# A change to a kernel

A Trainium2 kernel in raw Bass. Each change is traced through the code before it is run; then its result is given, and at the end why.

## The inputs

The reference program's inputs, by name, type and shape:

~~~text
x: float32 [16, 224, 512]
ctx_1024: float32 [16, 750, 512]
L0_attn_wq: float32 [512, 512]
L0_attn_aq: float32 [16, 512]
L0_attn_bq: float32 [512, 16]
L0_attn_wk: float32 [512, 512]
L0_attn_ak: float32 [16, 512]
L0_attn_bk: float32 [512, 16]
L0_attn_wv: float32 [512, 512]
L0_attn_av: float32 [16, 512]
L0_attn_bv: float32 [512, 16]
L0_attn_wo: float32 [512, 512]
L0_attn_ao: float32 [16, 512]
L0_attn_bo: float32 [512, 16]
L0_xattn_sa_wq: float32 [512, 512]
L0_xattn_sa_bq: float32 [512]
L0_xattn_sa_wk: float32 [512, 512]
L0_xattn_sa_bk: float32 [512]
L0_xattn_sa_wv: float32 [512, 512]
L0_xattn_sa_bv: float32 [512]
L0_xattn_ln1_g: float32 [512]
L0_xattn_ln1_b: float32 [512]
L0_xattn_ca_wq: float32 [512, 512]
L0_xattn_ca_bq: float32 [512]
L0_xattn_ca_wk: float32 [512, 512]
L0_xattn_ca_bk: float32 [512]
L0_xattn_ca_wv: float32 [512, 512]
L0_xattn_ca_bv: float32 [512]
L0_xattn_ln2_g: float32 [512]
L0_xattn_ln2_b: float32 [512]
L0_xattn_fc1_w: float32 [512, 2048]
L0_xattn_fc1_b: float32 [2048]
L0_xattn_fc2_w: float32 [2048, 512]
L0_xattn_fc2_b: float32 [512]
L0_xattn_ln3_g: float32 [512]
L0_xattn_ln3_b: float32 [512]
L0_ffn_w1: float32 [2048, 512]
L0_ffn_b1: float32 [2048]
L0_ffn_w2: float32 [512, 2048]
L0_ffn_b2: float32 [512]
~~~

## The kernel

This version passes the check below. Parts that the changes do not touch are left out, as marked.

~~~python
from contextlib import ExitStack
import math
import concourse.bass as bass
from concourse import mybir
ALU = mybir.AluOpType
ACT = mybir.ActivationFunctionType
AX = mybir.AxisListType
F32 = mybir.dt.float32
F16 = mybir.dt.float16
BF16 = mybir.dt.bfloat16
P = 128
D = 512
DC = D // P
T = 224
HD = 32
GH = P // HD
G = D // P
TILES = (0, T - P)
S_X, S_WEIGHT = 4.0, 16.0
S_STACK = S_X * S_WEIGHT
S_ACT = 16.0
# ... lines 22 to 24 left out
S_QK = S_STACK * S_STACK
ROOT = math.sqrt(HD)
EXP_SCALE = 1.0 / (S_QK * ROOT)
# ... lines 28 to 31 left out
VW = 2 * HD + 1
ST_RING = 3
FF = 2048
# ... lines 35 to 49 stand in the diff
                 "S2 k0a splitc0 E1 S3 k0b norm S4 V0 q k1a M0 k1b V1 M1 spill S5 apply x0 x1 stack V2 V3 V4 M2 "
                 "S6 S7 V5 row v0a M3 S8 E0 v0b M4 S9 V6 V7 V8 S10 M5 S11 v1 M6 loadc0 S0 V9 V10 V11 M7 S1",
                 "E1 q M0 S2 S3 V0 c0 splitc1 k0a M1 S4 c1 k0b k1a M2 S5 V1 k1b row V2 S6 V3 M3 V4 S7 S8 v0a V5 M4 E0 "
                 "S9 v0b V6 M5 S10 spill S11 V7 v1 V8 M6 S0 V9 stack loadc1 V10 S1 V11 M7",
                 "E1 S2 S3 q V0 c2 V1 row V2 splitc2 c3 M0 S4 k1a M1 loadc2 S5 k1b M2 S6 S7 V3 V4 V5 k0a E0 M3 S8 k0b "
# ... lines 55 to 81 left out
def wait(eng, sem, value):
    if not isinstance(value, int) or value > 0:
        eng.wait_ge(sem, value)
def wait_apart(eng, sem, value, passed):
    wait(eng, sem, value)
# ... lines 87 to 137 left out
class Preparation:
    def __init__(self, sem, small, pieces, memory, sums):
        self.pieces, self.sums_at = pieces, sums
        self.loaded, self.stored = [sem("loaded0"), sem("loaded1")], [sem("stored0"), sem("stored1")]
        self.scaled, self.done, self.summed = sem("scaled"), sem("done"), sem("summed")
        self.sums_stored, self.sums_in, self.mean_step = sem("sums_stored"), sem("sums_in"), sem("mean_step")
        self.rows = memory[:, 0:2048].rearrange("p (s n) -> p s n", s=2)
# ... lines 145 to 147 left out
        self.loads, self.stores = {0: [], 1: []}, {0: [], 1: []}
# ... lines 149 to 199 left out
    def vector(self, dve, m):
# ... lines 201 to 203 left out
        if self.pieces[k][0] == "sum":
            column = self.pieces[k][2]
            dve.wait_ge(self.loaded[k % 2], self.loads[k % 2][k // 2] + 16)
# ... lines 207 to 217 left out
    def gpsimd(self, pool, m):
        k = m - 1
        if not 0 <= k < len(self.pieces) or self.pieces[k][0] in ("sum", "mean"):
            return
        place = k % 2
        rows, steps = self.rows[:, place, :], 2 * (self.worked(k)[1] - 1)
        pool.wait_ge(self.loaded[place], self.loads[place][k // 2] + 16)
        wait(pool, self.stored[place], self.stores[place][k // 2])
        if self.pieces[k][0] == "split":
            pool.tensor_scalar(rows, rows, self.pieces[k][4], 1.0, ALU.mult, ALU.mult).then_inc(self.scaled, 1)
            pool.wait_ge(self.scaled, steps + 1)
            pool.tensor_scalar(self.hi[:, place, :], rows, 1.0, 1.0, ALU.mult, ALU.mult).then_inc(self.scaled, 1)
            pool.wait_ge(self.scaled, steps + 2)
            pool.tensor_tensor(self.lo[:, place, :], rows, self.hi[:, place, :], ALU.subtract).then_inc(self.done, 1)
        else:
            which = self.pieces[k][2]
            pool.wait_ge(self.mean_step, 3)
            pool.tensor_scalar(rows, rows, self.inverse[:, which:which + 1], MAGIC, ALU.mult, ALU.add
                               ).then_inc(self.scaled, 1)
            pool.wait_ge(self.scaled, steps + 1)
            pool.tensor_scalar(rows, rows, -MAGIC, 1.0, ALU.add, ALU.mult).then_inc(self.scaled, 1)
            pool.wait_ge(self.scaled, steps + 2)
            pool.tensor_scalar(self.hi[:, place, :], rows, 1.0, -1.0, ALU.min, ALU.max
                               ).then_inc(self.done, 1)
class Memory:
    def __init__(self, nc, st):
        def sb(name, shape, dt=F32):
            return st.enter_context(nc.sbuf_tensor(f"at_{name}", shape, dt))
        self.sb = sb
# ... lines 247 to 257 left out
        self.x_parts = early[0:T // 2, 3072:4096].bitcast(F16).rearrange("p (t i d) -> p t i d", i=2, t=2)
        self.c_parts = prep[:, 0:3072].bitcast(F16).rearrange("p (c i d) -> p c i d", i=2, d=D)
# ... lines 260 to 270 left out
        def stack(flat, keys):
# ... lines 272 to 276 left out
        self.cross_stacks = [stack(flat, 6 * KC_CROSS) for flat in (
            first[:, 6144:8092].bitcast(F16), second[:, 3008:4956].bitcast(F16),
            stacks[:, 3896:7792], stacks[:, 0:3896])]
        self.cross_values = [value(flat, KC_CROSS, 6) for flat in (
# ... lines 281 to 286 stand in the diff
        self.o_sum = sb("o_sum", [P, 2, GH, HD])
        self.rden = sb("rden", [P, 2, 2, GH])
        self.o = self.o_flat[:, :].rearrange("p (b t d) -> p b t d", b=2, t=2)
        self.yn_flat = sb("yn", [P, 2 * D])
        self.z, self.yn, self.y = sb("z", [P, 2, D]), self.yn_flat[:, :].rearrange("p (t d) -> p t d", t=2), sb("y", [P, 2, D])
# ... lines 292 to 297 left out
        self.v_bias, self.gain, self.shift = sb("v_bias", [P, D]), sb("gain", [P, D]), sb("shift", [P, D])
# ... lines 299 to 322 left out
        layer, last = self.jobs[self.number[job] - 2]
        return layer.released(*last)
class Signals:
    def __init__(self, sem):
        self.x_rows_in = [sem("x_rows_in0"), sem("x_rows_in1")]
# ... lines 328 to 330 left out
        self.stacked = [sem("stacked0"), sem("stacked1")]
        self.mrow_in = [sem("mrow_in0"), sem("mrow_in1")]
# ... lines 333 to 338 stand in the diff
        self.ve_done, self.rstd_done = sem("ve_done"), sem("rstd_done")
        self.yn_done, self.stored = sem("yn_done"), sem("stored")
# ... lines 341 to 343 left out
        self.c_rows_in = [sem(f"c_rows_in{n}") for n in range(3)]
        self.x_hi_done, self.x_split, self.c_hi_done, self.c_split = (
            sem("x_hi_done"), sem("x_split"), sem("c_hi_done"), sem("c_split"))
        self.slots_set, self.rows_clear = sem("slots_set"), sem("rows_clear")
        self.xt_in, self.ct_in = [sem("xt_in0"), sem("xt_in1")], [sem("ct_in0"), sem("ct_in1")]
        self.b_cols_in, self.b_cols_done = sem("b_cols_in"), sem("b_cols_done")
class Attention:
    STACK_DMAS = 4
    def __init__(self, nc, signals, index, tag, mem, jobs, x_in, kv_in, x_out, w, biases, norm, before):
        self.index, self.tag, self.mem, self.jobs, self.before = index, tag, mem, jobs, before
        self.x_in, self.kv_in, self.x_out, self.w, self.biases, self.norm = x_in, kv_in, x_out, w, biases, norm
        self.NB = x_in.shape[0]
        self.b0, self.b_end = index * self.NB, (index + 1) * self.NB
        self.cross, self.causal = kv_in is not None, before is None
# ... lines 358 to 360 left out
        self.KC = self.KT // self.NCH
        self.QTILES = (2 if self.cross else 1) * GH
        self.PAIRS = self.NCH // 2 * GH
# ... lines 364 to 367 left out
        self.tile0, self.pair0 = (0, 0) if before is None else (before.tile_end, before.pair_end)
        self.tile_end = self.tile0 + G * self.NB * self.QTILES
        self.pair_end = self.pair0 + G * self.NB * self.PAIRS
        sb = mem.sb
        self.mx, self.mrow = mem.mx[1 if self.cross else 0], mem.mrow
        self.stats, self.mv, self.ve, self.rstd = mem.stats, mem.mv, mem.ve, mem.rstd
        self.spill = nc.dram_tensor(f"{tag}_spill", [2, P, 2 * T + 2 * self.KT], F16).ap()
        s = signals
        if biases is not None:
            self.b_cols, self.b_cols_done = sb(f"{tag}_b_cols", [P, 2, G]), s.b_cols_done
        self.x_rows_in, self.x_res_in, self.spilled, self.stacked, self.mrow_in = (
            s.x_rows_in, s.x_res_in, s.spilled, s.stacked, s.mrow_in)
# ... lines 380 to 385 stand in the diff
        self.w_in, self.z_done, self.res_done = s.w_in, s.z_done, s.res_done
        self.yg_done, self.y_done, self.v_bias_in, self.gain_in = s.yg_done, s.y_done, s.v_bias_in, s.gain_in
        self.c_rows_in, self.slots_set, self.rows_clear = s.c_rows_in, s.slots_set, s.rows_clear
        self.xt_in, self.ct_in = s.xt_in, s.ct_in
        self.x_hi_done, self.x_split, self.c_hi_done, self.c_split = s.x_hi_done, s.x_split, s.c_hi_done, s.c_split
# ... lines 391 to 405 left out
        if kind in self.ALL_JOBS and n != "first half":
            self.jobs.add(self, (kind, b, g), not self.by_scalar(kind), kind not in self.UNSPLIT_JOBS)
    def halves_of(self, kind, b, g):
        if kind in self.HALVED:
# ... lines 410 to 415 left out
        for kind in self.UNIT_JOBS:
# ... lines 417 to 426 left out
    def pair(self, b, g, n):
        return self.pair0 + (G * (b - self.b0) + g) * self.PAIRS + n
# ... lines 429 to 435 left out
        return self.stacks[self.place(b, g)][:, :, T:]
    def vs(self, b, g):
# ... lines 438 to 443 stand in the diff
        if self.by_scalar(kind):
            return self.proj_hi, self.hi_index[kind, b, g] + 1
        return self.proj_free, self.free_index[kind, b, g] + 1
    def inputs_in(self, b, kind):
        if not self.cross:
            return [self.released("x1", b, 0)]
        turn = (b - self.b0) // 2 + 1
# ... lines 451 to 463 left out
    def destination(self, kind, b, g, part):
        mem, KC, NCH, KT = self.mem, self.KC, self.NCH, self.KT
        if kind in ("x0", "x1"):
            k = int(kind[1])
            return mem.xt[:, b % 2, part, 2 * k:2 * k + 2, :], P, 2 * T, dict(c=2)
        if kind in ("ot0", "ot1"):
# ... lines 470 to 494 left out
        return S_X if kind[0] in "xo" else 1.0
    def parts_of(self, kind, b, g, bank):
        hi, lo, ps = self.destination(kind, b, g, 0)[0], self.destination(kind, b, g, 1)[0], self.source(kind, b, g, bank)
        if self.biases is None or kind[0] not in "qk":
# ... lines 499 to 505 left out
    def sync(self, sp, kind, b, g, n):
        mem, before = self.mem, self.before
        if kind == "load":
            if before is not None:
                sp.wait_ge(self.stored, 32 * (b - self.NB + 1))
            if b >= 2 and self.back(b, 2).cross:
                sp.wait_ge(self.x_split, b - 1 - self.b0)
            elif b >= 2:
                sp.wait_ge(self.proj_full, self.full_index["x1", b - 2, 0] + 1)
            for t, q0 in enumerate(TILES):
                rows, q0 = (T // 2, t * T // 2) if self.cross else (P, q0)
                sp.dma_start(mem.x_rows[0:rows, b % 2, t, :], self.x_in[b - self.b0, q0:q0 + rows, :]
                             ).then_inc(self.x_rows_in[b % 2], 16)
        elif kind == "load c":
            if b == self.b0:
                sp.wait_ge(self.rows_clear, 1)
            wait(sp, self.c_split, 3 * (b - self.b0 - 1) + n + 1 if b > self.b0 else 0)
            rows = self.kv_in[b - self.b0]
            if n < 2:
                two = rows[2 * n * P:(2 * n + 2) * P, :].rearrange("(c p) d -> p c d", p=P)
# ... lines 526 to 530 left out
        elif self.cross and kind in ("x0", "x1"):
# ... lines 532 to 538 left out
        elif self.cross and kind in self.IN_JOBS:
# ... lines 540 to 594 left out
        for rows, chunks, at in tiles:
# ... lines 596 to 607 left out
    def project(self, pe, kind, b, g, bank, n, halves):
        mem, w, KC, KT = self.mem, self.w_part, self.KC, self.KT
# ... lines 610 to 627 left out
        for w0, rows, t0, nt, at in wanted:
# ... lines 629 to 633 left out
    def tensor(self, pe, kind, b, g, n):
        mem, QTILES, HALF = self.mem, self.QTILES, self.HALF
        KC, KT, NCH = self.KC, self.KT, self.NCH
        if kind in self.ALL_JOBS:
# ... lines 638 to 643 left out
            if kind in ("x0", "x1"):
                if kind == "x0":
                    pe.wait_ge(self.x_rows_in[b % 2], 32 * (b // 2 + 1))
# ... lines 647 to 649 left out
            elif kind in ("ot0", "ot1"):
                pe.wait_ge(self.o_done, self.no(b, G - 1, 1, 1))
# ... lines 652 to 677 left out
        elif kind == "max":
# ... lines 679 to 681 left out
            if self.cross or n == 0 and g == 0 and b == self.b0:
                wait(pe, self.max_done, self.tile(b, g, n))
# ... lines 684 to 688 left out
            else:
                wait(pe, self.max_done, self.tile(b, g, n) - 1)
# ... lines 691 to 703 left out
        elif kind == "scores":
            qs, ks = self.qs(b, g), self.ks(b, g)
            if n == 0:
# ... lines 707 to 714 stand in the diff
                first = self.causal and c > 0
                q0, at = (c * KC if self.causal else 0), (c - c0) * T
                if first:
                    pe.matmul(mem.ps_st[0:KC, bank, at:at + T], mem.mask_eye[0:KC, 0:KC], mem.mask_k[:, c, :],
# ... lines 719 to 721 left out
                if self.causal and not first:
                    last = pe.matmul(mem.ps_st[0:KC, bank, at:at + KC], mem.mask_eye[0:KC, 0:KC],
                                     mem.mask_k[:, c, 0:KC], start=False, stop=True)
            last.then_inc(self.st_full, 1)
        elif kind == "values":
            vs = self.vs(b, g)
            if n % HALF == 0:
# ... lines 729 to 735 stand in the diff
                    at = (c - c0) * T + q0
                    both = [(mem.p_hi[0:KC, n % 4, at:at + P], VW), (mem.p_lo[0:KC, n % 4, at:at + P], HD + 1)]
                    for k, (left, cols) in enumerate(both if c == 0 else both[::-1]):
# ... lines 739 to 743 left out
    def scalar(self, act, kind, b, g, n):
        mem, HALF = self.mem, self.HALF
        if n == "first half":
            return
        if kind in self.ALL_JOBS and self.by_scalar(kind):
            act.wait_ge(self.proj_full, self.full_index[kind, b, g] + 1)
            wait(act, self.mrow_in[g % 2], 16 * ((G * b + g) // 2))
            act.activation(self.mrow[:, g % 2, :], mem.ps_proj[0:GH, self.jobs.bank(kind, b, g), 0:T], ACT.Copy, bias=LIFT,
                           scale=-1.0 / S_QK).then_inc(self.proj_hi, 1)
        elif kind in self.ALL_JOBS and kind not in self.UNSPLIT_JOBS:
            if kind[0] in "qk" and kind == self.first_stacked(b, g):
                wait(act, self.spilled[g % 2], 16 * ((G * b + g) // 2))
# ... lines 756 to 764 left out
        elif kind == "scores":
            m = self.pair(b, g, n)
            act.wait_ge(self.st_full, m + 1)
# ... lines 768 to 774 stand in the diff
                wait(act, self.osum_done, self.no(b, g, 1, -1))
                wait(act, self.rden_done, self.no(b, g, 1, -1))
            act.copy(mem.o_raw[:, g % 2, :, 2 * VW * n:2 * VW * (n + 1)], mem.ps_pv).then_inc(self.pv_evac, 1)
    def vector(self, dve, kind, b, g, n):
        mem, before = self.mem, self.before
        if n == "first half":
            return
        if kind in self.ALL_JOBS and not self.by_scalar(kind):
            bank = self.jobs.bank(kind, b, g)
            if kind[0] == "y":
                t = int(kind[1])
                dve.wait_ge(self.proj_full, self.full_index[kind, b, g] + 1)
                if t == 0:
                    wait(dve, self.yn_done, 2 * b)
                    dve.wait_ge(self.x_res_in[b % 2], 32 * (b // 2 + 1))
                dve.scalar_tensor_tensor(mem.z[:, t, :], mem.ps_proj[:, bank, :], 1.0 / S_STACK, mem.x_res[:, b % 2, t, :],
                                         ALU.mult, ALU.add).then_inc(self.proj_free, 1)
            elif kind == "row":
                dve.wait_ge(self.proj_full, self.full_index[kind, b, g] + 1)
                wait(dve, self.mrow_in[g % 2], 16 * ((G * b + g) // 2))
                dve.tensor_scalar(self.mrow[:, g % 2, :], mem.ps_proj[0:GH, bank, 0:T], -1.0 / S_QK, LIFT,
                                  ALU.mult, ALU.add).then_inc(self.proj_free, 1)
# ... lines 797 to 804 left out
        elif kind == "max":
# ... lines 806 to 809 left out
                dve.tensor_reduce(self.mx[:, at, t, h:h + 1], mem.ps_qk[:, :, 0:self.KT // 2], AX.XY, ALU.max
                                  ).then_inc(self.max_done, 1)
# ... lines 812 to 818 stand in the diff
        elif kind == "evacuate" and n == 1:
            dve.wait_ge(self.pv_evac, self.no(b, g, 2, 2))
            wait(dve, self.o_done, self.no(b, g, 1, -1))
            dve.reciprocal(mem.rden[:, g % 2, :, :].unsqueeze(3), self.o_view(g, HD, HD + 1)).then_inc(self.rden_done, 1)
        elif kind == "norm":
# ... lines 824 to 829 left out
            wait(dve, self.yn_done, 2 * b)
# ... lines 831 to 833 left out
        elif kind == "set slot":
            if g >= 2:
                dve.wait_ge(self.pv_done, before.pair_end)
# ... lines 837 to 844 left out
        elif kind == "apply":
            dve.wait_ge(self.rstd_done, b + 1)
            if self.norm is None:
                wait(dve, self.stored, 32 * b)
            else:
                wait(dve, self.y_done, b - self.NB)
            for t in range(2):
                dve.tensor_scalar((mem.y if self.norm is None else mem.yn)[:, t, :], mem.z[:, t, :], self.mv[:, t, 0:1],
                                  self.rstd[:, t:t + 1], ALU.subtract, ALU.mult).then_inc(self.yn_done, 1)
# ... lines 854 to 881 stand in the diff
            wait(pool, self.o_done, u)
            pool.tensor_tensor(mem.o_sum[:, :, :, :], self.o_view(g, 0, HD), self.o_view(g, HD + 1, VW), ALU.add
# ... lines 884 to 892 left out
            pool.tensor_tensor(out, mem.o_sum[:, :, :, :],
                               mem.rden[:, g % 2, :, :].unsqueeze(3).to_broadcast([P, 2, GH, HD]),
                               ALU.mult).then_inc(self.o_done, 1)
# ... lines 896 to 902 left out
            if g == G - 1 and not self.has_wo:
                pool.wait_ge(self.o_done, u + 1)
                pool.wait_ge(self.res_done, b - self.NB + 1)
                wait(pool, self.yn_done, 2 * b)
# ... lines 907 to 912 left out
            pool.tensor_tensor(self.rstd[:, :], self.ve[:, :], mem.neghalf[:, :], ALU.pow).then_inc(self.rstd_done, 1)
        elif kind == "apply" and self.norm is not None:
# ... lines 915 to 923 stand in the diff
class FeedForward:
    ROWS = 2 * P
    FC, FB = FF // P, FF // 512
    def __init__(self, sem, mem, jobs, cross, x_in, x_skip, x_out, fc1, fc2, bit1, bit2, bit_biases, norm, b1_cols, b2_in,
                 w_mean):
        self.mem, self.jobs, self.cross = mem, jobs, cross
# ... lines 930 to 932 left out
        self.last = self.NB - 1
        self.fc1, self.fc2, self.bit1, self.bit2, self.bit_biases, self.norm = fc1, fc2, bit1, bit2, bit_biases, norm
# ... lines 935 to 941 left out
        self.x_rows_in = [sem("x_rows_in0"), sem("x_rows_in1")]
        self.skip_in, self.skip_done, self.stored = sem("skip_in"), sem("skip_done"), sem("stored")
# ... lines 944 to 955 left out
        self.counts, self.at, self.g_index = dict.fromkeys(self.STEPS, 0), {}, {}
    def views(self, mem):
# ... lines 958 to 965 left out
        self.full = mem.masks[:, 1024:2048].rearrange("p (i n) -> p i n", i=2)
# ... lines 967 to 981 left out
        at = 0
        def carve(*shape):
            nonlocal at
            n = math.prod(shape)
            part = small[:, at:at + n]
# ... lines 987 to 995 left out
    def step(self, b):
        def of(kind, at, tiles=(0, 1), n=0):
            return self, kind, at, tiles, n
        now, late, later, soon = 0 <= b < self.NB, 0 <= b - 1 < self.NB, 0 <= b - 2 < self.NB, b + 1 < self.NB
# ... lines 1000 to 1053 left out
        yield from (of(kind, 0) for kind in ("norm5", "apply5", "x5", "x_scale", "x_round", "xq in"))
# ... lines 1055 to 1071 left out
        if kind in self.F_JOBS:
            if n == 0:
                self.jobs.take_bank(self, (kind, b, 0))
        elif kind in self.G_JOBS:
# ... lines 1076 to 1094 left out
    def sync(self, sp, kind, b, tiles, n):
        cross = self.cross
# ... lines 1097 to 1121 left out
        elif kind == "load":
            if b < 2:
                sp.wait_ge(cross.x_split, cross.NB)
            else:
                sp.wait_ge(self.z_done, 2 * (b - 1))
            sp.wait_ge(cross.stored, 32 * (cross.b0 + (self.ROWS * (b + 1) - 1) // T + 1))
            for t in range(2):
                sp.dma_start(self.x_rows[:, b % 2, t, :], self.x_in[b, t * P:(t + 1) * P, :]).then_inc(self.x_rows_in[b % 2], 16)
# ... lines 1130 to 1142 left out
        elif kind == "hq in":
            for t in tiles:
                sp.wait_ge(self.h_dve, self.done("h_dve", "h_round", b, t))
                wait(sp, self.d_full, 2 * (b - 1) + t + 1 if b > 0 else 0)
                sp.dma_start(self.hqt[:, :, t * P:(t + 1) * P], self.hq[t], transpose=True).then_inc(self.hqt_in[t], 16)
        elif kind == "apply6":
            for t in tiles:
                sp.wait_ge(self.y_dve, self.done("y_dve", kind, b, t))
                sp.dma_start(self.x_out[b, t * P:(t + 1) * P, :], self.y[:, t, :]).then_inc(self.stored, 16)
    def tensor(self, pe, kind, b, tiles, n):
        mem, ROWS, FB, FC = self.mem, self.ROWS, self.FB, self.FC
        if kind in self.F_JOBS:
# ... lines 1155 to 1158 left out
            if j < 2:
                if j == 0:
                    pe.wait_ge(self.x_rows_in[b % 2], 32 * (b // 2 + 1))
# ... lines 1162 to 1179 left out
        elif kind in self.C0_PARTS or kind == "c1":
            t, chunks = tiles[0], range(FC)
            if t == 0:
                part, size = self.C0_PARTS.index(kind), FC // len(self.C0_PARTS)
                chunks = chunks[part * size:(part + 1) * size]
            if t == 0:
                pe.wait_ge(self.f_lo, self.f_number(f"f{chunks[0] // 2}", b) + 1)
# ... lines 1187 to 1195 left out
                                     start=c == 0 and k == 0, stop=c == FC - 1 and k == 2)
            if chunks[-1] == FC - 1:
                last.then_inc(self.c_full, 1)
# ... lines 1199 to 1205 stand in the diff
                pe.wait_ge(self.w1_in, 16)
            pe.wait_ge(self.xqt_in[t], 16 * (b + 1))
            for c in range(DC):
# ... lines 1209 to 1211 left out
        elif kind in ("d0", "d1"):
            t = tiles[0]
            if b == 0 and t == 0:
                pe.wait_ge(self.w2_in, 16 * len(self.w2_pieces))
                pe.wait_ge(self.cross.pv_evac, self.cross.no(self.cross.b_end, 0, 2, 0))
            pe.wait_ge(self.hqt_in[t], 16 * (b + 1))
            wait(pe, self.z2_done, 2 * b + t - 1)
# ... lines 1219 to 1222 left out
    def scalar(self, act, kind, b, tiles, n):
        mem, ROWS, FB = self.mem, self.ROWS, self.FB
        if kind[0] == "f" and kind[1] != "x" and n < 3:
            return
        if kind in self.F_JOBS:
# ... lines 1228 to 1230 left out
            wait(act, self.f_lo, number - 1)
            if j < 2:
                act.activation(self.full[:, j % 2, :], src, ACT.Copy, scale=S_ACT)
                act.activation(self.xt[:, 0, 2 * j:2 * j + 2, :], src.rearrange("p (c t) -> p c t", c=2), ACT.Copy,
                               scale=S_ACT).then_inc(self.f_free, 1)
# ... lines 1236 to 1242 left out
        elif kind == "x5":
            act.wait_ge(self.x_dve, self.done("x_dve", "apply5", b, tiles[0]))
            for t in tiles:
                wait(act, self.xqt_in[t], 16 * b)
# ... lines 1247 to 1249 left out
        elif kind[0:4] == "gelu":
# ... lines 1251 to 1255 left out
            wait(act, self.hqt_in[t], 16 * b if k % FB == 0 else 0)
# ... lines 1257 to 1273 left out
    def scales(self, dve, which, chain, first, pool_chain, pool_count, columns, tiles):
        at = slice(tiles[0], tiles[-1] + 1)
# ... lines 1276 to 1278 left out
        dve.tensor_scalar(ms, ms, 1.0 / (D if which == 0 else FF), EPS, ALU.mult, ALU.add).then_inc(chain, 1)
# ... lines 1280 to 1286 left out
        mem, FB, z = self.mem, self.FB, self.z
        if kind[0] == "f" and kind[1] != "x" and n < 3:
            return
        if kind in self.F_JOBS:
# ... lines 1291 to 1335 left out
        elif kind in self.G_JOBS:
# ... lines 1337 to 1377 left out
        at = slice(tiles[0], tiles[-1] + 1)
# ... lines 1379 to 1382 left out
    def gpsimd(self, pool, kind, b, tiles, n):
        mem, at, t0 = self.mem, slice(tiles[0], tiles[-1] + 1) if tiles else None, tiles[0] if tiles else None
        def rows_of(vector):
            return vector[:, :].unsqueeze(1).to_broadcast([P, len(tiles), D])
        if kind == "skip add":
            pool.wait_ge(self.skip_in, 32 * (b + 1))
            if b == 0:
                pool.wait_ge(self.vectors_in, 64)
            pool.tensor_tensor(self.skip_rows, self.skip_rows, rows_of(mem.shift), ALU.add).then_inc(self.skip_done, 1)
        elif kind == "x bias":
            pool.wait_ge(self.x_rows_in[b % 2], 32 * (b // 2 + 1))
            pool.wait_ge(self.f_full, self.f_number("fx1", b) + 1)
            if b == 0:
                pool.wait_ge(self.b2_in, 16)
            pool.tensor_tensor(self.x_rows[:, b % 2], self.x_rows[:, b % 2], rows_of(mem.b2_row), ALU.add
                               ).then_inc(self.x_biased, 1)
        elif kind == "norm3":
            pool.wait_ge(self.x_dve, self.done("x_dve", kind, b, t0))
            self.root(pool, 0, self.x_pool, self.begun("x_pool", kind, b, t0, 0), tiles)
        elif kind == "apply3":
            pool.wait_ge(self.x_dve, self.done("x_dve", kind, b, t0))
            self.link(pool, pool.tensor_tensor(self.z[:, at, :], self.z[:, at, :], rows_of(mem.gain), ALU.mult), self.x_pool,
                      self.begun("x_pool", kind, b, t0, 1))
            pool.wait_ge(self.skip_done, b + 1)
            pool.tensor_tensor(self.z[:, at, :], self.z[:, at, :], self.skip_rows[:, at, :], ALU.add).then_inc(self.x_pool, 1)
        elif kind == "norm5":
            pool.wait_ge(self.x_dve, self.done("x_dve", kind, b, t0))
            self.root(pool, 1, self.x_pool, self.begun("x_pool", kind, b, t0, 0), tiles)
        elif kind == "x_scale":
            pool.wait_ge(self.x_dve, self.begun("x_dve", kind, b, t0, 2))
            pool.tensor_tensor(self.rms[:, 0, at], self.ms[:, 0, at], mem.neghalf[:, 0:len(tiles)], ALU.pow
                               ).then_inc(self.x_pool, 1)
        elif kind == "h_scale":
            pool.wait_ge(self.h_dve, self.begun("h_dve", kind, b, t0, 3))
            pool.tensor_tensor(self.rms[:, 1, at], self.ms[:, 1, at], mem.neghalf[:, 0:len(tiles)], ALU.pow
                               ).then_inc(self.h_pool, 1)
        elif kind == "bias2":
            pool.wait_ge(self.z2_done, 2 * b + tiles[-1] + 1)
            pool.tensor_tensor(self.z2[:, at, :], self.z2[:, at, :], rows_of(self.bb2), ALU.add).then_inc(self.y_pool, 1)
        elif kind == "last":
            pool.wait_ge(self.y_dve, self.done("y_dve", kind, b, t0))
            self.root(pool, 2, self.y_pool, self.begun("y_pool", kind, b, t0, 0), tiles)
def pipeline(nc, sems, x, ctx, x1, x2, x3, out, attn, loras, sa_parts, sa_bias, ln1, ca_parts, ca_bias, ln2, f1_parts, fc1_b,
             f2_parts, fc2_b, ln3, w1, bit1_b, w2, bit2_b, prep, sums):
    st = ExitStack()
    def sem(name):
        return sems.enter_context(nc.semaphore(f"at_{name}"))
    with st:
        mem, jobs, signals = Memory(nc, st), Jobs(), Signals(sem)
        causal = Attention(nc, signals, 0, "causal", mem, jobs, x, None, x1, attn, None, None, None)
        own = Attention(nc, signals, 1, "self", mem, jobs, x1, None, x2, sa_parts, sa_bias, ln1, causal)
        cross = Attention(nc, signals, 2, "cross", mem, jobs, x2, ctx, x3, ca_parts, ca_bias, ln2, own)
        layers, NB = [causal, own, cross], x.shape[0]
        pieces = []
        for n, d in enumerate(attn):
            rows = d.rearrange("(c p) n -> p c n", p=P)
            for c in (0, 2):
                pieces.append((rows[:, c:c + 2, :], *(part[:, c:c + 2, 512 * n:512 * (n + 1)] for part in causal.w_part)))
        weights = causal.first_weights = WeightSplit(sem, pieces, loras, mem.stage, mem.ab, mem.ps_lora)
        preparation = Preparation(sem, lambda name, shape: mem.sb(name, shape)[:, :], prep, mem.prep, sums)
# ... lines 1443 to 1447 left out
        PREP_GROUPS = ((0, 1, 2), (0, 3))
        def resolve(b, g=0):
            b, g = b + g // G, g % G
            return (layers[b // NB], b, g) if 0 <= b < NB * len(layers) else None
        def step(layer, b, g):
            turn = None
            if layer.index < 2 and g in PREP_GROUPS[layer.index]:
                turns = PREP_GROUPS[layer.index]
                turn = layer.index * NB * len(PREP_GROUPS[0]) + (b - layer.b0) * len(turns) + turns.index(g)
# ... lines 1457 to 1462 stand in the diff
                if token[:-1] in table.HALVED:
                    token, part = token[:-1], "first half" if token[-1] == "a" else 0
                if kind == "S":
                    at, what = resolve(b, g + (0 if n >= layer.AHEAD else 1)), ("scores", n)
                elif kind == "V":
                    at, what = (layer, b, g), ("values", n)
                elif kind == "M":
                    at, what = resolve(b, g + layer.MAX_AHEAD), ("max", n)
                elif kind == "E":
                    at, what = resolve(b, g - n), ("evacuate", n)
                elif token == "row":
                    at, what = resolve(b, g + layer.ROW_AHEAD), ("row", 0)
                elif token in layer.UNIT_JOBS or token in ("spill", "stack"):
                    at, what = resolve(b, g + layer.JOBS_AHEAD), (token, part)
                elif token in layer.IN_JOBS:
# ... lines 1478 to 1486 stand in the diff
                elif token == "residual":
                    at, what = (layer, b, 0), (token, 0)
                else:
                    at, what = resolve(b - (2 if token == "store" and table is causal else 1)), (token, 0)
# ... lines 1491 to 1494 left out
                if token == "stack" and turn is not None and turn < len(prep) + 2:
                    yield at[0], "stack", at[1], at[2], 0
                    yield None, "prep", 0, 0, turn
                    continue
                if kind in ("E", "S", "M") or token in ("row", "spill", "stack") or token in at[0].UNIT_JOBS:
# ... lines 1500 to 1505 stand in the diff
            yield from loads(0)
            yield None, "weights", 0, 0, 0
# ... lines 1508 to 1519 stand in the diff
                yield causal, "scores", 0, 0, n
        def spread(work, among):
            for n, event in enumerate(among):
                yield from work[n * len(work) // len(among):(n + 1) * len(work) // len(among)]
# ... lines 1524 to 1532 stand in the diff
                    steps.append([(cross, kind, b0 + at, 0, n) for kind, at, n in loads.get((b, g), [])]
                                 + list(step(own, b0 + b, g)))
            for events in steps[:7]:
                yield from events
# ... lines 1537 to 1539 left out
            rest = [e for events in steps[7:] for e in events] + [(own, "evacuate", b0 - 1, G - 1, 1)]
            early = cross.inputs(0) + list(cross.unit(0)) + list(cross.unit(1))
            yield from spread(early, rest)
            for g in (2, 3):
# ... lines 1544 to 1552 stand in the diff
            work = list(cross.unit(2)) + cross.inputs(1)
            yield from spread(work, [m for u in range(cross.MAX_AHEAD) for m in cross.maxima(u)])
            yield cross, "row", b0, 0, 0
            for n in range(cross.AHEAD):
                yield cross, "scores", b0, 0, n
        def turnover():
# ... lines 1559 to 1568 left out
            rows = [n for n, event in enumerate(steps[1]) if event[1] == "row"][0]
# ... lines 1570 to 1573 left out
            yield cross, "evacuate", last, G - 1, 1
            yield of("w in", 0)
            yield of("skip", 0, 0, 1)
            yield from parts[0:3]
# ... lines 1578 to 1583 stand in the diff
            yield from parts[5:]
            yield from rest[2 * ffn.FB:]
        events = list(start())
        for b in range(NB):
            for g in range(G):
# ... lines 1589 to 1599 left out
        last = cross.b_end - 1
# ... lines 1601 to 1610 left out
        for layer, kind, b, g, n in events:
# ... lines 1612 to 1615 left out
        def _(sp):
            for layer, kind, b, g, n in events:
# ... lines 1618 to 1633 left out
                elif kind == "third weights":
                    preparation.stored_through(sp, 11)
                    sp.wait_ge(causal.proj_free, causal.free_index["y1", NB - 1, 0] + 1)
                    cross.sync(sp, "weights in", cross.b0, 0, 0)
            preparation.sync_end(sp)
            sp.wait_ge(signals.stored, 32 * NB * len(layers))
            sp.wait_ge(ffn.stored, 32 * ffn.NB)
# ... lines 1641 to 1702 left out
def decoder_layer(nc, x, ctx, attn, loras, sa, sa_bias, ln1, ca, ca_bias, ln2, fc1, fc1_b, fc2, fc2_b, ln3,
                  bit1, bit1_b, bit2, bit2_b, out):
    x1, x2, x3 = (nc.dram_tensor(n, list(x.shape), F32).ap() for n in ("x1", "x2", "x3"))
    def scratch(name, shape, dt=F16):
        return nc.dram_tensor(name, shape, dt).ap()
# ... lines 1708 to 1714 left out
    split, add, round_ = [], [], []
# ... lines 1716 to 1738 left out
def kernel(**inputs):
# ... lines 1740 to 1744 left out
    def give(name, a):
        a = np.ascontiguousarray(a)
        arrays[name] = a
        return nc.dram_tensor(name, a.shape, mybir.dt.from_np(a.dtype), kind="ExternalInput").ap()
    def row(prefix, *names):
# ... lines 1750 to 1769 left out
~~~

## The check

Each version is built for the chip and then run in the instruction-level simulator with its race detector on. The run must end, and the outputs must be finite and agree with the reference within bounds. A version can fail by a data race, a semaphore race, a deadlock, NaN or inf, wrong values, a read of memory that it has not written, or a refusal by the build. The simulator fills memory that was never written with NaN and refuses most reads of bytes that still belong to an earlier tile.

## Change 1, to the kernel above

~~~diff
--- before.py
+++ after.py
@@ -35,15 +35,15 @@
 KC_CROSS = 125
 KT_PAD = 752
 ORDERS = {
-    "causal": (("S1 E1 M0 M1 row S2 qka qkb S3 spill V0 residual stack M2 V1 v0a M3 E0 V2 v0b load S0 V3",
+    "causal": (("S1 E1 M0 M1 row S2 qka qkb S3 spill V0 residual stack M2 V1 v0a M3 E0 V2 v0b S0 V3",
                  "E1 S1 row M0 S2 store qka M1 qkb v0a S3 V0 v0b V1 E0 M2 spill ot0 stack S0 V2 ot1 M3 V3",
                  "E1 S1 S2 x0 M0 V0 qka S3 V1 qkb M1 spill S0 E0 y0a y0b x1 M2 M3 V2 v0a v0b stack y1a y1b row V3",
-                 "M0 norm E1 S1 qka M1 S2 qkb V0 V1 M2 row E0 S3 M3 S0 v0a v0b V2 spill apply V3 stack"),
+                 "M0 norm load E1 S1 qka M1 S2 qkb V0 V1 M2 row E0 S3 M3 S0 v0a v0b V2 spill apply V3 stack"),
                (5, 3, 2, 1)),
-    "self": (("M0 S1 residual load S2 E1 qka M1 S3 qkb V0 spill V1 E0 M2 M3 row S0 V2 V3 v0a v0b stack",
+    "self": (("M0 S1 residual S2 E1 qka M1 S3 qkb V0 spill V1 E0 M2 M3 row S0 V2 V3 v0a v0b stack",
                  "M0 norm row M1 S1 S2 S3 qka E1 qkb v0a V0 M2 spill M3 V1 E0 v0b V2 V3 stack apply S0",
                  "x0 S1 S2 M0 E1 qka qkb V0 S3 V1 M1 E0 v0a v0b spill x1 stack V2 V3 M2 M3 S0 row",
-                 "S1 store qka E1 M0 S2 M1 V0 qkb spill V1 M2 E0 S3 v0a v0b M3 S0 V2 row V3 stack"),
+                 "S1 store load qka E1 M0 S2 M1 V0 qkb spill V1 M2 E0 S3 v0a v0b M3 S0 V2 row V3 stack"),
                (5, 3, 2, 1)),
     "cross": (("c4 E1 S2 k0a V0 V1 M0 k0b V2 M1 S3 q row M2 S4 V3 k1a M3 residual c5 S5 k1b M4 S6 V4 S7 S8 V5 v0a M5 "
                  "E0 S9 v0b V6 S10 spill V7 load M6 splitx S11 S0 V8 v1 S1 stack V9 M7 V10 V11",
@@ -281,6 +281,7 @@
             second[:, 4956:5736].bitcast(F16), prep[:, 3072:3852].bitcast(F16),
             values[:, 1560:3120], values[:, 0:1560])]
         self.p_flat, self.o_raw_flat, self.o_flat = sb("p", [P, 1792]), sb("o_raw", [P, 2048]), sb("o", [P, 2048])
+        self.p_full = sb("p_full", [P, 2 * T])
         self.p_hi, self.p_lo = (self.p_flat[:, n * 896:(n + 1) * 896].bitcast(F16).rearrange("p (r t) -> p r t", r=4)
                                 for n in range(2))
         self.o_raw = self.o_raw_flat[:, 0:1040].rearrange("p (g t v) -> p g t v", g=2, t=2)
@@ -333,6 +334,7 @@
         self.qk_full, self.max_done = sem("qk_full"), sem("max_done")
         self.st_full, self.exp_done, self.lo_done, self.pv_done = (
             sem("st_full"), sem("exp_done"), sem("lo_done"), sem("pv_done"))
+        self.pool_lo_done = sem("pool_lo_done")
         self.pv_evac, self.rden_done, self.osum_done, self.o_done = (
             sem("pv_evac"), sem("rden_done"), sem("osum_done"), sem("o_done"))
         self.stats_done, self.mv_done = sem("stats_done"), sem("mv_done")
@@ -380,6 +382,7 @@
         self.proj_full, self.proj_hi, self.proj_free = s.proj_full, s.proj_hi, s.proj_free
         self.qk_full, self.max_done = s.qk_full, s.max_done
         self.st_full, self.exp_done, self.lo_done, self.pv_done = s.st_full, s.exp_done, s.lo_done, s.pv_done
+        self.pool_lo_done = s.pool_lo_done
         self.pv_evac, self.rden_done, self.osum_done, self.o_done = s.pv_evac, s.rden_done, s.osum_done, s.o_done
         self.stats_done, self.mv_done, self.ve_done, self.rstd_done = s.stats_done, s.mv_done, s.ve_done, s.rstd_done
         self.yn_done, self.stored = s.yn_done, s.stored
@@ -438,6 +441,24 @@
         return self.values[self.place(b, g)]
     def st_bank(self, b, g, n):
         return self.pair(b, g, n) % ST_RING
+    def lo_by_pool(self, n):
+        return self.cross and n % 4 == 3
+    def lo_ready(self, b, g, n):
+        pair = self.pair(b, g, n)
+        turn, at = divmod(pair - self.pair0, 4)
+        if self.lo_by_pool(n):
+            return self.pool_lo_done, turn + 1
+        return self.lo_done, self.pair0 + 3 * turn + at + 1 if self.cross else pair + 1
+    def st_bank_left(self, n):
+        pair = self.pair(self.b_end - 1, G - 1, n)
+        return (self.exp_done, pair + 1) if self.lo_by_pool(n) else self.lo_ready(self.b_end - 1, G - 1, n)
+    def st_bank_released(self, b, g, n):
+        pair = self.pair(b, g, n) - ST_RING
+        if pair < self.pair0 or not self.cross:
+            return self.lo_done, pair + 1
+        b_, n_ = divmod(pair - self.pair0, G * self.PAIRS)
+        g_, n_ = divmod(n_, self.PAIRS)
+        return (self.exp_done, pair + 1) if self.lo_by_pool(n_) else self.lo_ready(self.b0 + b_, g_, n_)
     def by_scalar(self, kind):
         return self.cross and kind == "row"
     def released(self, kind, b, g):
@@ -707,8 +728,7 @@
                 pe.wait_ge(self.mrow_in[g % 2], 16 * ((G * b + g) // 2 + 1))
                 if self.cross and b == self.b0:
                     pe.wait_ge(self.slots_set, 2 * g + 2)
-            m = self.pair(b, g, n)
-            wait(pe, self.lo_done, m - ST_RING + 1)
+            wait(pe, *self.st_bank_released(b, g, n))
             bank = self.st_bank(b, g, n)
             h, c0 = n // (NCH // 2), 2 * (n % (NCH // 2))
             for c in (c0, c0 + 1):
@@ -729,7 +749,7 @@
                 wait(pe, self.pv_evac, self.no(b, g, 2, n // HALF))
             if n == 0:
                 pe.wait_ge(self.proj_free, self.free_index[self.LAST_V, b, g] + 1)
-            pe.wait_ge(self.lo_done, self.pair(b, g, n + 1))
+            pe.wait_ge(*self.lo_ready(b, g, n))
             h, c0 = n // (NCH // 2), 2 * (n % (NCH // 2))
             for c in (c0, c0 + 1):
                 for t, q0 in enumerate(TILES):
@@ -768,7 +788,8 @@
             wait(act, self.pv_done, m - 3)
             scores = mem.ps_st[0:self.KC, self.st_bank(b, g, n), 0:2 * T]
             act.activation(mem.p_hi[0:self.KC, n % 4, :], scores, ACT.Exp, scale=EXP_SCALE)
-            act.activation(scores, scores, ACT.Exp, scale=EXP_SCALE).then_inc(self.exp_done, 1)
+            full = mem.p_full[0:self.KC, :] if self.lo_by_pool(n) else scores
+            act.activation(full, scores, ACT.Exp, scale=EXP_SCALE).then_inc(self.exp_done, 1)
         elif kind == "evacuate":
             act.wait_ge(self.pv_done, self.pair(b, g, HALF * (n + 1)))
             if n == 0:
@@ -812,7 +833,7 @@
             else:
                 dve.tensor_reduce(self.mx[:, at, :, n], mem.ps_qk[:, n % 2, 0:2 * T].rearrange("p (t k) -> p t k", t=2),
                                   AX.X, ALU.max).then_inc(self.max_done, 1)
-        elif kind == "scores":
+        elif kind == "scores" and not self.lo_by_pool(n):
             dve.wait_ge(self.exp_done, self.pair(b, g, n + 1))
             dve.tensor_tensor(mem.p_lo[0:self.KC, n % 4, :], mem.ps_st[0:self.KC, self.st_bank(b, g, n), 0:2 * T],
                               mem.p_hi[0:self.KC, n % 4, :], ALU.subtract).then_inc(self.lo_done, 1)
@@ -854,28 +875,40 @@
     def gpsimd(self, pool, kind, b, g, n):
         mem, at = self.mem, b - self.b0
         if kind == "split x":
-            pool.wait_ge(self.x_rows_in[b % 2], 32 * (b // 2 + 1))
-            if at >= 1:
-                pool.wait_ge(self.xt_in[(b - 1) % 2], 32 * ((at - 1) // 2 + 1))
             rows = mem.x_rows[0:T // 2, b % 2, :, :]
-            pool.tensor_scalar(rows, rows, S_X, 1.0, ALU.mult, ALU.mult).then_inc(self.x_hi_done, 1)
-            pool.wait_ge(self.x_hi_done, 2 * at + 1)
-            pool.tensor_scalar(mem.x_parts[:, :, 0, :], rows, 1.0, 1.0, ALU.mult, ALU.mult).then_inc(self.x_hi_done, 1)
-            pool.wait_ge(self.x_hi_done, 2 * at + 2)
-            pool.tensor_tensor(mem.x_parts[:, :, 1, :], rows, mem.x_parts[:, :, 0, :], ALU.subtract
-                               ).then_inc(self.x_split, 1)
+            if n == 0:
+                pool.wait_ge(self.x_rows_in[b % 2], 32 * (b // 2 + 1))
+                pool.tensor_scalar(rows, rows, S_X, 1.0, ALU.mult, ALU.mult).then_inc(self.x_hi_done, 1)
+            elif n == 1:
+                if at >= 1:
+                    pool.wait_ge(self.xt_in[(b - 1) % 2], 32 * ((at - 1) // 2 + 1))
+                pool.wait_ge(self.x_hi_done, 2 * at + 1)
+                pool.tensor_scalar(mem.x_parts[:, :, 0, :], rows, 1.0, 1.0, ALU.mult, ALU.mult).then_inc(self.x_hi_done, 1)
+            else:
+                pool.wait_ge(self.x_hi_done, 2 * at + 2)
+                pool.tensor_tensor(mem.x_parts[:, :, 1, :], rows, mem.x_parts[:, :, 0, :], ALU.subtract
+                                   ).then_inc(self.x_split, 1)
         elif kind == "split c":
-            chunks = slice(2 * n, 2 * n + 2)
-            pool.wait_ge(self.c_rows_in[n], (16 if n < 2 else 32) * (at + 1))
-            if at >= 1:
-                pool.wait_ge(self.ct_in[(b - 1) % 2], 96 * ((at - 1) // 2 + 1))
+            two, n = divmod(n, 3)
+            chunks = slice(2 * two, 2 * two + 2)
             rows = mem.c_rows[:, chunks, :]
-            pool.tensor_scalar(rows, rows, S_X, 1.0, ALU.mult, ALU.mult).then_inc(self.c_hi_done, 1)
-            pool.wait_ge(self.c_hi_done, 6 * at + 2 * n + 1)
-            pool.tensor_scalar(mem.c_parts[:, chunks, 0, :], rows, 1.0, 1.0, ALU.mult, ALU.mult).then_inc(self.c_hi_done, 1)
-            pool.wait_ge(self.c_hi_done, 6 * at + 2 * n + 2)
-            pool.tensor_tensor(mem.c_parts[:, chunks, 1, :], rows, mem.c_parts[:, chunks, 0, :], ALU.subtract
-                               ).then_inc(self.c_split, 1)
+            if n == 0:
+                pool.wait_ge(self.c_rows_in[two], (16 if two < 2 else 32) * (at + 1))
+                pool.tensor_scalar(rows, rows, S_X, 1.0, ALU.mult, ALU.mult).then_inc(self.c_hi_done, 1)
+            elif n == 1:
+                if at >= 1:
+                    pool.wait_ge(self.ct_in[(b - 1) % 2], 96 * ((at - 1) // 2 + 1))
+                pool.wait_ge(self.c_hi_done, 6 * at + 2 * two + 1)
+                pool.tensor_scalar(mem.c_parts[:, chunks, 0, :], rows, 1.0, 1.0, ALU.mult, ALU.mult
+                                   ).then_inc(self.c_hi_done, 1)
+            else:
+                pool.wait_ge(self.c_hi_done, 6 * at + 2 * two + 2)
+                pool.tensor_tensor(mem.c_parts[:, chunks, 1, :], rows, mem.c_parts[:, chunks, 0, :], ALU.subtract
+                                   ).then_inc(self.c_split, 1)
+        elif kind == "scores" and self.lo_by_pool(n):
+            pool.wait_ge(self.exp_done, self.pair(b, g, n + 1))
+            pool.tensor_tensor(mem.p_lo[0:self.KC, n % 4, :], mem.p_full[0:self.KC, :], mem.p_hi[0:self.KC, n % 4, :],
+                               ALU.subtract).then_inc(self.pool_lo_done, 1)
         elif kind == "evacuate" and n == 1:
             u = G * b + g
             pool.wait_ge(self.pv_evac, self.no(b, g, 2, 2))
@@ -915,9 +948,12 @@
             pool.wait_ge(self.yn_done, 2 * b + 2)
             if at == 0:
                 pool.wait_ge(self.gain_in, 32 * self.index)
-            wait(pool, self.stored, 32 * b)
             pool.tensor_tensor(mem.yn[:, :, :], mem.yn[:, :, :], mem.gain[:, :].unsqueeze(1).to_broadcast([P, 2, D]),
                                ALU.mult).then_inc(self.yg_done, 1)
+            if not self.cross:
+                self.gpsimd(pool, "shift", b, g, n)
+        elif kind == "shift":
+            wait(pool, self.stored, 32 * b)
             pool.wait_ge(self.yg_done, b - self.NB + 1)
             pool.tensor_tensor(mem.y[:, :, :], mem.yn[:, :, :], mem.shift[:, :].unsqueeze(1).to_broadcast([P, 2, D]),
                                ALU.add).then_inc(self.y_done, 1)
@@ -1199,7 +1235,8 @@
         elif kind in self.G_JOBS:
             index, bank = self.g_index[kind, b, tiles[0]], self.g_bank(kind, b, tiles[0])
             if index == 0:
-                pe.wait_ge(self.cross.lo_done, self.cross.pair_end)
+                for n in (2, 3):
+                    pe.wait_ge(*self.cross.st_bank_left(self.cross.PAIRS - 4 + n))
             wait(pe, self.g_free, index - 1)
             t, f = tiles[0], int(kind[1]) % FB
             if b == 0 and kind == "g0":
@@ -1457,6 +1494,7 @@
             table = causal if layer is own and b == own.b0 else layer
             if layer is own and b == own.b0 + 1 and g == 1:
                 yield causal, "store", b - 2, 0, 0
+            later = []
             for token in table.order[g]:
                 kind, n = token.rstrip("0123456789"), token[len(token.rstrip("0123456789")):]
                 part, n = 0, int(n or 0)
@@ -1478,9 +1516,9 @@
                     late = layer.cross and g == 0
                     at, what = None if late and b == layer.b0 else resolve(b + (1 if late else 2)), (token, part)
                 elif kind in ("splitx", "splitc"):
-                    at, what = resolve(b + 2), (kind[:-1] + " " + kind[-1], n)
+                    at, what = resolve(b + 2), (kind[:-1] + " " + kind[-1], 3 * n)
                 elif kind in ("load", "loadc"):
-                    at = resolve(b + (3 if layer.cross else 2))
+                    at = resolve(b + (3 if layer.cross else 4))
                     what = ("load" if kind == "load" else "load c", n)
                 elif token in causal.OUT_JOBS:
                     at, what = resolve(b - 1), (token, part)
@@ -1500,6 +1538,13 @@
                     yield at[0], what[0], at[1], at[2], what[1]
                 else:
                     yield at[0], what[0], at[1], 0 if kind != "V" else g, what[1]
+                if kind in ("splitx", "splitc"):
+                    later += [(at[0], what[0], at[1], 0, what[1] + part) for part in (1, 2)]
+                elif token == "apply" and at[0].cross:
+                    later.append((at[0], "shift", at[1], 0, 0))
+                elif kind == "S" and later:
+                    yield later.pop(0)
+            yield from later
         def start():
             def loads(b):
                 yield causal, "load", b, 0, 0
@@ -1508,12 +1553,14 @@
             yield from causal.inputs(0)
             yield from loads(1)
             yield from causal.unit(0)
+            yield from loads(2)
             yield from causal.unit(1)
             work = causal.inputs(1)
             for u in range(2, causal.JOBS_AHEAD):
                 work += list(causal.unit(u))
             maxima = [m for u in range(causal.MAX_AHEAD) for m in causal.maxima(u)]
             yield from spread(work, maxima)
+            yield from loads(3)
             for g in range(causal.ROW_AHEAD):
                 yield causal, "row", 0, g, 0
             for n in range(causal.AHEAD):
@@ -1524,9 +1571,10 @@
                 yield event
         def change():
             b0 = cross.b0
-            loads = {(-3, 0): [("load", 0, 0), ("load c", 0, 0)], (-3, 1): [("load c", 0, 1), ("split x", 0, 0)],
-                     (-3, 2): [("load c", 0, 2), ("split c", 0, 0)], (-3, 3): [("split c", 0, 1), ("load c", 1, 0)],
-                     (-2, 0): [("split c", 0, 2), ("load c", 1, 1), ("load", 1, 0)], (-2, 1): [("load c", 1, 2)]}
+            loads = {(-3, 0): [("load", 0, 0), ("load c", 0, 0)], (-3, 1): [("load c", 0, 1), ("split x", 0, 0), ("split x", 0, 1), ("split x", 0, 2)],
+                     (-3, 2): [("load c", 0, 2)] + [("split c", 0, part) for part in (0, 1, 2)],
+                     (-3, 3): [("split c", 0, part) for part in (3, 4, 5)] + [("load c", 1, 0)],
+                     (-2, 0): [("split c", 0, part) for part in (6, 7, 8)] + [("load c", 1, 1), ("load", 1, 0)], (-2, 1): [("load c", 1, 2)]}
             steps = []
             for b in range(-3, 0):
                 for g in range(G):
@@ -1544,9 +1592,10 @@
                 for n in range(2):
                     yield cross, "set slot", b0, g, n
             yield cross, "v bias in", b0, 0, 0
-            yield cross, "split x", b0 + 1, 0, 0
-            for n in range(3):
-                yield cross, "split c", b0 + 1, 0, n
+            for part in range(3):
+                yield cross, "split x", b0 + 1, 0, part
+            for part in range(9):
+                yield cross, "split c", b0 + 1, 0, part
             yield cross, "load", b0 + 2, 0, 0
             for n in range(3):
                 yield cross, "load c", b0 + 2, 0, n
@@ -1578,6 +1627,7 @@
             yield cross, "norm", last, 0, 0
             yield from parts[3:5]
             yield cross, "apply", last, 0, 0
+            yield cross, "shift", last, 0, 0
             yield cross, "store", last, 0, 0
             yield of("vectors in", 0)
             yield of("skip add", 0, 0, 1)
~~~

### Trace

1. The diff, hunk by hunk.
- ORDERS: `load` moves from group 0 to group 3 in "causal" and "self" (`x_rows`, `x_rows_in`).
- New SBUF `p_full`, [128, 448] fp32.
- New semaphore `pool_lo_done`, copied into each layer.
- Helpers `lo_by_pool`, `lo_ready`, `st_bank_left`, `st_bank_released`.
- PE scores and values wait through the helpers.
- ACT's second Exp writes `p_full` when cross and n % 4 == 3.
- DVE skips those pairs; Pool computes their `p_lo`.
- Pool splits x and c are cut into three events each.
- "apply" on Pool is cut; `shift` carries the `stored` wait.
- FFN G job waits `st_bank_left`.
- `step`: a `later` list, n becomes 3n, non-cross `load` looks 4 ahead.
- `start`: `loads(2)`, `loads(3)`; `change` and `turnover` emit the parts and `shift`.

2. Counts. Six chunks give PAIRS = 12 for cross (tokens S0 to S11 agree). Let r = pair − pair0; r % 4 = n % 4. `lo_ready`: r=0 gives `lo_done` pair0+1, r=2 gives pair0+3, r=3 gives `pool_lo_done` 1, r=4 gives pair0+4, r=7 gives pool 2. DVE has incremented four times after r=4. The counts match.

3. Score banks. Scores r=3 reuses the bank of r=0 and waits `lo_done` pair0+1. Scores r=6 reuses the bank of r=3 and waits `exp_done` pair0+4, posted by the last PSUM reader, since Pool reads only SBUF. For the first cross pairs, `pair < self.pair0` keeps the old count. FFN: `st_bank_left(10)` is `lo_done` pair0+3·turn+3 and `st_bank_left(11)` is `exp_done` pair_end. Pair 9 was an earlier DVE operation, before the one whose increment is awaited. No stale `pair_end` wait on `lo_done` is printed.

4. Is `p_full` overwritten while Pool reads it? ACT at m waits `wait(act, self.pv_done, m - 3)`: values of m−4 are done, and those waited `pool_lo_done`. That chain closes it, and also covers `p_hi` and `p_lo` slot 3. The first write precedes the first read through `exp_done`. All Pool operands are SBUF, starting at partition 0. Growth is 1792 bytes per partition; the total cannot be formed from the printed lines.

5. Does Pool order block values? Parts come out after an S token, and waits they carry existed before. Part 1 of split c waits `ct_in` of the previous batch, issued earlier on SP. For "apply", `shift` follows the next S and waits `stored` 32·b, a store a whole batch earlier. The `store` token position in the cross order is left out; if it precedes `shift` in the event list, SP merely waits on `y_done`, which Pool reaches independently unless scores depend on later SP work. Lines 1491 to 1494 (handling of `at is None`) are left out; a `continue` there protects `at[0]`.

6. Are all loads emitted once? `start` loads 0 to 3. `step(b, 3)` loads b+4 from b=0. The table is causal or self for layers 0 and 1, both with `load` in group 3. For targets in cross (b+4 ≥ cross.b0), the filter lies in the left-out lines 1491 to 1494, and `change` supplies b0, b0+1, b0+2. Coverage holds as printed.

7. Slot reuse of `x_rows`. `load` b waits `proj_full` for "x1" of b−2. In `step`, IN_JOBS resolve to `b + 2` for non-cross, and `x0`, `x1` sit in group 2. So `step(b, 2)` transposes batch b+2, and `step(b, 3)` loads b+4 into the slot of b+2, after x1 of b+2. The order is consistent. In `start`, inputs(0) precedes `loads(2)` and inputs(1) precedes `loads(3)`. `x_rows_in[b % 2]` at 32·(b//2+1): load b+2 is issued only after x1 of b completed, so no count is filled early.

8. The DRAM dependency. A load for layer "self" has `sp.wait_ge(self.stored, 32 * (b - self.NB + 1))`: batch b−NB of causal must be stored. In the causal table, `store` resolves to `b - 2` and sits in group 1: `step(b, 1)` stores b−2. `step(b', 3)` loads b'+4 and needs the store of b'+4−NB. The stores issued on SP before that point reach b'−2. The condition is b'+4−NB ≤ b'−2, so NB ≥ 6. Previously `step(b', 0)` loaded b'+2 with stores up to b'−3: NB ≥ 5. At the seam: `step(own, b0, ·)` uses the causal table and stores b0−2; `step(own, b0+1, 1)` stores causal b0−1 first; its group 3 loads b0+5, needing causal 5, fine for NB ≥ 6. NB is `x.shape[0]`, 16 by the input list. PREP_GROUPS gives 3·NB+2·NB turns for at least a dozen pieces. An NB below 6 would deadlock.

9. Seam between self and cross. Does `load` of cross b0 collide with slot use by self? `change` places it at (−3, 0): `step(own, b0−3, 0)`. Its wait: `b >= 2`, back(b,2) is self, so `proj_full` for "x1" of b0−2. That x1 is issued in `step(b0−4, 2)`, earlier. The load of self b0−2 is in `step(b0−6, 3)`, of b0−1 in `step(b0−5, 3)`, x1 of b0−1 in `step(b0−3, 2)`, and cross load b0+1 at (−2, 0) follows it. The `stored` wait for cross b0 needs self batch b0−NB stored, unchanged. Old `step(b0−2, 0)` and `step(b0−1, 0)` resolved loads onto cross batches b0, b0+1 that `change` also loads, so a filter for cross targets must already exist in the passing code; new targets b0 to b0+3 come from `step(b0−4 … b0−1, 3)`. Whether it drops these depends on its left-out text; a filter on layer drops them all.

10. Pool neighbours and removed waits. Part 0 of the splits scales `rows` in place without the `xt_in`/`ct_in` wait; that wait protects `x_parts` and `c_parts`, first written in part 1, which keeps it. `x_parts` and `c_parts` are views of `early` and `prep`; part 0 touches neither view. The moved `stored` wait protected `mem.y`, written in `shift`, which keeps it. The gain multiply writes only `yn`, ordered by `yn_done` 2b+2. `y_done` order and count are unchanged: one `shift` per batch, by recursion for self, `later` for cross, and `turnover` for the last. The first cross step's `apply` resolves to self b0−1, where `at[0].cross` is false and the recursion runs. Parts stay in order since `later` is first-in first-out and is flushed at group end, so `x_hi_done` and `c_hi_done` counts hold.

11. Is `mem.gain`/`shift` reloaded before a delayed `shift`? For the last batch `shift` precedes `store` and "vectors in"; the waits of that load are left out, and it follows the store's wait on SP.

12. Weighing. No printed line gives a certain fault. The riskiest new access is ACT's write of `p_full` against Pool's read, closed by `wait(act, self.pv_done, m - 3)` through `pe.wait_ge(*self.lo_ready(b, g, n))`. Residual risks: a deadlock from the longer load distance or from delayed parts against SP's in-order waits, and SBUF space. The forecast is a pass.

Verdict before the run: it passes the check (chance of passing: 62 in 100).

### Result

The version passed the check. It also gave the right result on a Trainium2 chip.

## Why change 1 passed

A near version deadlocked:

~~~text
DeadlockException: Deadlock detected!
simulate(): machine quiescent with 33 timeline(s) still parked — deadlock:
  core 0 I-3121: parked on SemWait { wait: SyncWait { sync_type: semaphore, id: 207, ant_name: Some("at_ffn_h_dve"), wait_mode: sem_ge_imm, wait_value: Some(17), wait_reg: None }, receive_overhead_ns: 0 }
  core 0 I-40850: parked on SemWait { wait: SyncWait { sync_type: semaphore, id: 117, ant_name: Some("at_lo_done"), wait_mode: sem_ge_imm, wait_value: Some(1280), wait_reg: None }, receive_overhead_ns: 12 }
[cut]
~~~

From that version to this one:

~~~diff
--- before.py
+++ after.py
@@ -450,4 +450,7 @@
             return self.pool_lo_done, turn + 1
         return self.lo_done, self.pair0 + 3 * turn + at + 1 if self.cross else pair + 1
+    def st_bank_left(self, n):
+        pair = self.pair(self.b_end - 1, G - 1, n)
+        return (self.exp_done, pair + 1) if self.lo_by_pool(n) else self.lo_ready(self.b_end - 1, G - 1, n)
     def st_bank_released(self, b, g, n):
         pair = self.pair(b, g, n) - ST_RING
@@ -1233,5 +1236,6 @@
             index, bank = self.g_index[kind, b, tiles[0]], self.g_bank(kind, b, tiles[0])
             if index == 0:
-                pe.wait_ge(self.cross.lo_done, self.cross.pair_end)
+                for n in (2, 3):
+                    pe.wait_ge(*self.cross.st_bank_left(self.cross.PAIRS - 4 + n))
             wait(pe, self.g_free, index - 1)
             t, f = tiles[0], int(kind[1]) % FB
~~~

The most fragile place is the count of `lo_done`. With `lo_by_pool` true for cross pairs with `n % 4 == 3`, DVE skips every fourth pair, so `lo_done` ends at pair0 plus three quarters of the cross pairs and never reaches `pair_end`. The rule comes from the code: every wait on `lo_done` that counts to or past the first skipped pair must be restated, in the new count or on another semaphore.

The near version kept `pe.wait_ge(self.cross.lo_done, self.cross.pair_end)` in the first G job of `FeedForward.tensor`. Its message shows I-40850 parked on `at_lo_done` at 1280; this wait is the only line removed, and the version without it passes. If 1280 is `pair_end`, then 16·NB + 16·NB + 48·NB gives NB = 16 and pair0 = 512, and `lo_done` stops at 512 + 576 = 1088. I-3121 on `at_ffn_h_dve` likely waits downstream of the stalled PE. In the original kernel DVE incremented once per pair, which met the wait.

This version waits through `st_bank_left(self.cross.PAIRS - 4 + n)`. Pair 10 gives `lo_done` 512 + 3·191 + 3 = 1088, the last DVE subtraction. Pair 11 gives `exp_done` at `pair_end`, posted by ACT's last read of that bank; Pool reads `p_full` in SBUF. Pair 9 precedes pair 10 on DVE's queue, which the Trainium skill's page "PSUM — Partial Sum Buffer" calls strict FIFO. An unreachable wait would likely hang a chip as well (not run).

The trace in hindsight. The forecast was right. Step 3 decided it: it recounted both `st_bank_left` waits and found no remaining printed `pair_end` wait on `lo_done`, the fault of the near version. Step 4 closed the reuse of `p_full`.

Step 8's "needing causal 5" stands: the load of b0+5 waits for `stored` at 32·6, which the stores of causal batches 0 to 5 meet.

Steps 5, 6, 9 and 11 rested on left-out lines. The pass settles SBUF space, the load distance and the delayed parts; 1280 read as `pair_end` gives NB = 16.

To carry over. When some of a semaphore's increments move to another engine and a new semaphore, recount every wait on the old one, including waits in later stages that use an end total such as `pair_end`.
